# A change to a kernel

A Trainium2 kernel in raw Bass. Each change is traced through the code before it is run; then its result is given, and at the end why.

## The inputs

From the reference program:

~~~python
kernel_name = 'mk_vit_tower_d2_tok_img768_r4_172b73'
~~~

The reference program's inputs, by name, type and shape:

~~~text
x: float32 [128, 3, 64, 64]
L0_tok_ln_gamma: float32 [3840]
L0_tok_ln_beta: float32 [3840]
L0_tok_W: float32 [192, 3840]
L0_tok_b: float32 [192]
L0_attn_w_qkv: float32 [576, 192]
L0_attn_b_qkv: float32 [576]
L0_attn_w_proj: float32 [192, 192]
L0_attn_b_proj: float32 [192]
L0_ffn_gate_w: float32 [192, 4]
L0_ffn_gate_b: float32 [4]
L0_ffn_gate_center: float32 [4]
L0_ffn_w1: float32 [4, 192, 768]
L0_ffn_b1: float32 [4, 768]
L0_ffn_w2: float32 [4, 768, 192]
L0_ffn_b2: float32 [4, 192]
L1_attn_w_key: float32 [512, 192]
L1_attn_w_value: float32 [512, 192]
L1_attn_w_query: float32 [512, 192]
L1_attn_w_gate: float32 [8, 192]
L1_attn_w_out: float32 [192, 512]
L1_ffn_w_fc: float32 [192, 6144]
L1_ffn_w_proj: float32 [6144, 192]
L1_ffn_w_gate: float32 [192, 8]
~~~

## The kernel

This version passes the check below. Parts that the changes do not touch are left out, as marked.

~~~python
from contextlib import ExitStack
import concourse.bass as bass
from concourse import mybir
F32 = mybir.dt.float32
BF16 = mybir.dt.bfloat16
I32 = mybir.dt.int32
I16 = mybir.dt.int16
U32 = mybir.dt.uint32
ALU = mybir.AluOpType
ACT = mybir.ActivationFunctionType
AX = mybir.AxisListType
IMGS, CH, SIDE = 128, 3, 64
PATCH = 16
GRID = SIDE // PATCH
NTOK = GRID * GRID
TOKS = IMGS * NTOK
# ... lines 17 to 46 left out
TOK_ROWS = (0, 3, 1, 2)
# ... lines 48 to 60 left out
def build(nc, x_strips, x_blocks, tok_w, tok_w_un, tok_gb, tok_b, consts, qkv_w, qkv_b, proj_w, proj_b,
          gate0_w, gate0_b, ffn0_a, ffn0_b, ffn0_2, ffn0_b2, lin_q, lin_kT, lin_vT, lin_oT, lin_gT,
          gate1_w, ffn1_a, ffn1_b, ffn1_2, rows0, rows1, made0, made1, out):
    with ExitStack() as ctx:
# ... lines 65 to 67 left out
        def sem(name):
            if name not in sems:
                sems[name] = ctx.enter_context(nc.semaphore(name))
            return sems[name]
        cst = sb("cst", [128, C_END])
        h = sb("h", [128, NTOK, DIM])
        xn = sb("xn", [128, NTOK, DIM])
# ... lines 75 to 77 left out
        stat = sb("stat", [128, 512])
# ... lines 79 to 98 left out
        at = 0
# ... lines 100 to 131 left out
        F1 = dict(n=1, E=E1, sel=2, tiles=TILES1, rows=K1, w1a=ffn1_a, w1b=ffn1_b, w2=view(0, [E1 * HCH * DIM]),
                  seg=C_SEG + E0 * 16, src=rows1, made=made1)
        F0 = dict(n=0, E=E0, sel=1, tiles=TILES0, rows=K1 + 1, w1a=ffn0_a, w1b=ffn0_b, w2=view(f0_at, [E0 * HCH * DIM]),
# ... lines 135 to 144 left out
        gate_neg = [[sb(f"gate{n}_neg{c}", [rows, E]) for c, rows in enumerate((128, K1))] for n, E in enumerate((E0, E1))]
# ... lines 146 to 153 left out
        xnf = xn[:].rearrange("p a b -> p (a b)")
# ... lines 155 to 160 left out
        at = E1 * HCH * DIM
# ... lines 162 to 234 left out
        def tok_ps(t):
            return sum_ps(f"y{t // GRID}", t % GRID)
# ... lines 237 to 264 left out
        def _(sp):
# ... lines 266 to 291 left out
            for tile, part, row, n in QKV_TILES:
                sp.dma_start(wnat[part:part + n, tile, :], qkv_w[row:row + n, :]).then_inc(sem("wnat_in"), 16)
                col = 128 * tile + part
                sp.dma_start(wT1[K1:K1 + 1, col:col + n], qkv_b[:, row:row + n]).then_inc(sem("bias_in"), 16)
# ... lines 296 to 309 left out
            def rows_out(F):
                for i in range(4):
                    sp.wait_ge(sem("xn_act"), 4 * (1 + F["n"]) + i + 1)
                    sp.dma_start(F["src"].rearrange("(b t) c -> b t c", t=NTOK)[:, 4 * i:4 * i + 4, :],
                                 xn[:, 4 * i:4 * i + 4, :]).then_inc(sem(f"rows_out{F['n']}"), 16)
# ... lines 315 to 421 left out
        def _(act):
# ... lines 423 to 443 left out
            def norms(stage, i):
                for t in (4 * i + 2, 4 * i + 3):
                    ins = act.activation(xn[:, t, :], h[:, t, :], ACT.Identity, bias=stat[:, 480 + t:481 + t], scale=stat[:, 464 + t:465 + t])
                ins.then_inc(sem("xn_act"), 1)
            def all_norms(n):
                act.wait_ge(sem("near_xn"), 5 + 2 * n)
                for i in range(4):
                    for t in range(4 * i, 4 * i + 4):
                        ins = act.activation(xn[:, t, :], h[:, t, :], ACT.Identity, bias=stat[:, 480 + t:481 + t], scale=stat[:, 464 + t:465 + t])
                    ins.then_inc(sem("xn_act"), 1)
            def first_norms(n):
                act.wait_ge(sem("near_xn"), n + 1)
                norms(0, TOK_ROWS[n])
            def turned(n):
                i = TOK_ROWS[n]
                act.wait_ge(sem("xT_ps"), n + 1)
                for x, rws, off in ((xT0, slice(0, 128), 0), (xT1, slice(0, K1), 1)):
                    if n < 3 or off == 0:
                        act.activation(of_row(x[rws], i), ps[rws, TURN_AT[i] + off, :].rearrange("p (j b) -> p b j", j=4),
                                       ACT.Copy).then_inc(sem(f"xT{off}_ready"), 1)
            first_norms(0)
            first_norms(1)
            turned(0)
            turned(1)
            act.wait_ge(sem("wfq_int"), 1)
            for t in range(5):
                ins = act.activation(wnat[:, t, :], wnat[:, t, :], ACT.Copy, scale=stat[:, 80 + t:81 + t])
            ins.then_inc(sem("wfq_ready"), 1)
            act.wait_ge(sem("wT_ps"), 1)
            act.activation(wT0[:, 0:512], ps[:, 6, :], ACT.Copy)
            act.activation(wT0[:, 512:576], ps[:, 7, 0:64], ACT.Copy)
            act.activation(wT1[0:K1, 0:512], ps[0:K1, 2, :], ACT.Copy)
            act.activation(wT1[0:K1, 512:576], ps[0:K1, 3, 0:64], ACT.Copy).then_inc(sem("wT_ready"), 1)
            def transposed(stage):
                for i in range(4):
                    bank = turn_bank(stage, i)
                    act.wait_ge(sem("xT_ps"), 4 * stage + i + 1)
                    act.activation(xT0[:, 512 * i:512 * i + 512], ps[:, bank, :], ACT.Copy).then_inc(sem("xT0_ready"), 1)
                    act.activation(xT1_half(stage, i), ps[0:K1, bank + 1, :], ACT.Copy).then_inc(sem("xT1_ready"), 1)
            def queries(g, mt):
                n, i = 3 * g + QK_PARTS[g].index(mt), QK_ROWS[g]
                act.wait_ge(sem("qkv_ps"), n + 1)
                parts = slice(0, 64) if mt == 2 else slice(0, 128)
                src = qk_ps(n, parts)
                if mt == 0:
                    ins = act.activation(of_row(q0, i), src.rearrange("p (b t) -> p b t", t=4), ACT.Copy)
                elif mt == 1:
                    for x in range(4):
                        ins = act.activation(of_keys(kk0, x, i), src.rearrange("p (x a t) -> p x a t", a=2, t=4), ACT.Copy,
                                             scale=key_mask[x])
                else:
                    for odd in range(2):
                        ins = act.activation(of_pairs(q1[64 * odd:64 * odd + 64], odd)[:, :, :, 4 * i:4 * i + 4], of_pairs(src, odd), ACT.Copy)
                ins.then_inc(sem("qk_act"), 1)
            def values(start, end):
                for n in range(12 + start, 12 + end):
                    act.wait_ge(sem("qkv_ps"), n + 1)
                    act.activation(v_sb[:, 2 * (n - 12):2 * (n - 12) + 2, :],
                                   ps[:, V_BANKS[n - 12], 0:2 * DIM].rearrange("p (a b) -> p a b", a=2),
                                   ACT.Copy, scale=0.5).then_inc(sem("v_act"), 1)
            def scores(g):
                act.wait_ge(sem("s_ps"), g + 1)
                src = ps[:, 4 * (g % 2):4 * (g % 2) + 3, :].rearrange("p r (a t c) -> p a t r c", a=2, t=4)
                for odd, (dst, mask) in enumerate(((S, mask_a), (S_odd, mask_b))):
                    ins = act.activation(dst[:, 4 * g:4 * g + 4, :].rearrange("p t (r c) -> p t r c", r=3), src[:, odd], ACT.Copy, scale=mask)
                ins.then_inc(sem("s_act"), 1)
# ... lines 510 to 520 stand in the diff
            for g in range(4):
                scores(g)
            values(0, 2)
            act.wait_ge(sem("wrow_in"), 1)
            for c in range(2):
                for x, col in ((0, 69 + 16 + c), (1, 96 + c), (2, 98 + c)):
                    act.activation(wrow[:, c, x, :], ones[0:96, :], ACT.Copy, scale=stat[0:96, col:col + 1])
            act.wait_ge(sem("gate_in"), 96)
            for n in range(2):
                act.activation(gate_neg[n][0][:], gate_w0[n][:], ACT.Copy, scale=-1 / DIM)
                ins = act.activation(gate_neg[n][1][:], gate_w1[n][0:K1], ACT.Copy, scale=-1 / DIM)
            ins.then_inc(sem("wproj_ready"), 1)
            act.wait_ge(sem("scalars"), 1)
            part_of = [(slice(1536 * x, 1536 * x + 1536), slice(96 * x, 96 * x + 96)) for x in range(2)]
            Sh = Ee[:, 1536:3072]
            act.activation(Sh, Sh, ACT.Identity, bias=stat[:, 10:11], scale=stat[:, 504:505]).then_inc(sem("lev_act"), 1)
            values(2, 4)
            v_rows = v_sb.rearrange("p t (h d) -> p (t h) d", h=HEADS)
            def on_diagonal(j, part):
                act.wait_ge(sem("r_ready"), 1)
                b = part_of[part][1]
                act.activation(vbd[:, b, j, :], v_rows[:, b], ACT.Copy, scale=stat[:, 244 + j:245 + j]).then_inc(sem("v_act"), 1)
            def powers(part):
                act.wait_ge(sem("q_ready"), part + 1)
                act.activation(half_ps[part].bitcast(I32), nq[:, part_of[part][0]], ACT.Copy,
                               scale=8388608.0, bias=157.0 * 8388608.0).then_inc(sem("power_ready"), 1)
            def squares(part):
                c = part_of[part][0]
                act.wait_ge(sem("r_ready"), part + 2)
                act.activation(Ee[:, c], dist[:, c], ACT.Square, scale=-1.0, bias=stat[:, 506:507]).then_inc(sem("power_ready"), 1)
            def guess(part):
                act.wait_ge(sem("exp_int"), part + 1)
                link(act.activation(half_ps[part], Ee[:, part_of[part][0]], ACT.Ln, scale=2.0 ** -30))
                act.activation(half_ps[part], half_ps[part], ACT.Exp, scale=-1.0).then_inc(sem("guess"), 1)
            def thirds(part):
                act.wait_ge(sem("ratio"), part + 1)
                c = part_of[part][0]
                act.activation(Ee[:, c], Ee[:, c].bitcast(I32), ACT.Copy, scale=4 / 3).then_inc(sem("thirds"), 1)
            values(4, 6)
            act.wait_ge(sem("v_act"), 3)
            powers(0)
            squares(0)
            values(6, 8)
            act.wait_ge(sem("v_act"), 8)
            powers(1)
# ... lines 566 to 635 left out
            act.wait_ge(sem("near_xn"), 6)
# ... lines 637 to 656 left out
        def _(pe):
            def keep_clock(count, bank=7):
                for _ in range(count):
                    pe.transpose(ps[:, bank, 0:128], ones, ident)
            def transposes(i):
                pe.wait_ge(sem("xn_ready"), i + 1)
                pe.wait_ge(sem("xn_act"), i + 1)
                row = TOK_ROWS[i]
                bank = TURN_AT[row]
                if i == 1:
                    pe.wait_ge(sem("xT0_ready"), 1)
                    pe.wait_ge(sem("xT1_ready"), 1)
                for j in range(4):
                    pe.transpose(ps[:, bank, 128 * j:128 * j + 128], xn[:, 4 * row + j, 0:128], ident)
                for j in range(4):
                    mm = pe.transpose(ps[0:K1, bank + 1, 128 * j:128 * j + 128], xn[:, 4 * row + j, 128:DIM], ident)
                mm.then_inc(sem("xT_ps"), 1)
            def turn_rows(stage, i, ready):
                pe.wait_ge(sem("h_row"), ready)
                if i >= 2:
                    pe.wait_ge(sem("xT0_ready"), 4 * stage + i - 1)
                    pe.wait_ge(sem("xT1_ready"), 4 * stage + i - 1)
# ... lines 679 to 684 left out
            def logits(F, i):
# ... lines 686 to 689 left out
                pe.wait_ge(sem("xT1_ready"), 4 * (1 + 2 * n) + i + 1)
# ... lines 691 to 706 left out
            def part(name, j, strip, rows, w, b, c):
                left[name, j] -= 1
                mm = pe.matmul(sum_ps(name, j), xs[rows, strip, 2 * j + b, 128 * c:128 * c + 128], w[rows],
# ... lines 710 to 731 left out
                return mm
            for n, (name, strip, P) in enumerate((("y0", 1, 1), ("y3", 3, 0), ("m2", 2, 2), ("y1", 1, 0), ("y2", 3, 1))):
                if n < 3:
                    pe.wait_ge(sem(f"x_in{strip}"), 16)
                if name == "m2":
                    pe.wait_ge(sem("w_row"), 1)
                if name == "y1":
                    pe.wait_ge(sem("tok_bc_ready"), 1)
                if name == "y2":
                    pe.wait_ge(sem("tok_out"), 4)
                for b in COLS:
                    if n >= 3 and b in (-1, 0):
                        pe.wait_ge(sem("x_less"), 2 * (n - 3) + 1 + (b == 0))
                    if (name, b) == ("m2", 1):
                        pe.wait_ge(sem("cst_in"), 16)
                        pe.wait_ge(sem("w_sums"), 2)
                        pe.wait_ge(sem("tok_b_in"), 16)
                        pe.matmul(ps[:, 4, 0:DIM], ones, sum_g[:, 0, :], start=True, stop=True)
                        pe.matmul(ps[:, 5, 0:DIM], ones, sum_b[:, 0, :], start=True, stop=False)
                        pe.matmul(ps[:, 5, 0:DIM], ones[0:1, :], tok_b_row[:], start=False, stop=True).then_inc(sem("tok_bc_ps"), 1)
                    if (name, b) == ("y2", 1):
                        pe.wait_ge(sem("tok_out"), 8)
                        transposes(0)
                    if (name, b) == ("y2", 0):
                        transposes(1)
                    if (name, b) == ("y2", 2):
                        pe.wait_ge(sem("xT0_ready"), 2)
                        pe.wait_ge(sem("xT1_ready"), 2)
                        pe.wait_ge(sem("wfq_ready"), 1)
                        turned_weights(0, slice(0, 128))
                    for c, j in columns(b):
                        w = w_row[:, 3 * (b + 1) + c, :] if P == 2 else w_of(P, b, c)
                        mm = part(name, j, strip, slice(0, 128), w, b, c)
                mm.then_inc(sem("tok_ps"), 1)
            pe.wait_ge(sem("m2_out"), 1)
            turned_weights(1, slice(128, DIM)).then_inc(sem("wT_ps"), 1)
            pe.wait_ge(sem("wT_ready"), 1)
            pe.wait_ge(sem("bias_in"), 16 * BIASES)
            pe.wait_ge(sem("ones_row"), 1)
            def qk_free(n):
                pe.wait_ge(sem("qk_act"), n + 1)
                if qk_dve_done(n):
                    pe.wait_ge(sem("k_dve"), qk_dve_done(n))
            def qk(g):
                pe.wait_ge(sem("xT0_ready"), g + 1)
# ... lines 777 to 782 stand in the diff
                    pe.matmul(qk_ps(n, slice(0, 128)), wT0[:, w], of_row(xT0, QK_ROWS[g]), start=True, stop=False)
                    pe.matmul(qk_ps(n, slice(0, 128)), wT1[:, w], of_row(xT1[0:K1 + 1], QK_ROWS[g]), start=False,
                              stop=True).then_inc(sem("qkv_ps"), 1)
            def values(start, end):
                for n in range(start, end):
                    if n in (3, 6):
                        pe.wait_ge(sem("v_act"), n // 3)
                    if n >= 2:
                        pe.wait_ge(sem("s_act"), 3 if n < 4 else 4)
                    for u in range(2):
                        cols = slice(128 * (2 * n + u), 128 * (2 * n + u) + 128)
                        o = ps[:, V_BANKS[n], DIM * u:DIM * u + DIM]
                        pe.matmul(o, xT0[:, cols], wT0[:, 384:576], start=True, stop=False)
                        mm = pe.matmul(o, xT1[0:K1 + 1, cols], wT1[:, 384:576], start=False, stop=True)
                    mm.then_inc(sem("qkv_ps"), 1)
            def scores(g):
                if g == 0:
                    qk_free(11)
                if g >= 2:
                    pe.wait_ge(sem("s_act"), g - 1)
                for tl in range(4):
                    for j in range(4):
                        col = 128 * (4 * g + tl) + 32 * j
                        low, high, own = slice(0, 64), slice(64, 128), slice(64 * (j % 2), 64 * (j % 2) + 64)
                        for r, (rows, q, k) in enumerate(((low, q0, kk0[:, col // 32]), (high, q0, kk0[:, col // 32]), (own, q1, kk1[:, col // 64]))):
                            o = ps[32 * j:32 * j + 32, 4 * (g % 2) + r, :].rearrange("p (a t s m) -> p a t s m", a=2, t=4, s=4)[:, :, tl]
                            mm = pe.matmul(o.rearrange("p a s m -> p s a m"), q[rows, col:col + 32],
                                           k[rows].rearrange("p (s a m) -> p s a m", s=4, a=2), start=True, stop=True, skip_group_check=True)
# ... lines 811 to 818 stand in the diff
                scores(g)
            values(0, 3)
            spread(0, 0, 1)
            values(3, 8)
            pe.wait_ge(sem("wproj_ready"), 1)
            pe.wait_ge(sem("s_dve"), 4)
            pe.wait_ge(sem("v_act"), 8)
            psb = [ps[:, b, :].bitcast(BF16) for b in range(8)]
            identb = identb_sb[:]
            for c in range(2):
                pe.transpose(psb[3][:, 96 * c:96 * c + 96], wp_bf[:, c, 0:128], identb[0:96, 0:96])
                pe.transpose(psb[3][0:K1, DIM + 96 * c:DIM + 96 * c + 96], wp_bf[:, c, 128:DIM], identb[0:96, 0:96])
            for c in range(2):
                for n, o in enumerate((ps[:, 4, 0:DIM], ps[:, 4, DIM:2 * DIM], ps[:, 3, DIM:2 * DIM])):
                    pe.matmul(o[:, 96 * c:96 * c + 96], wrow[:, c, n, :], ident[0:96, 0:96], start=True, stop=True)
            for n in range(2):
                for x, (o, rows, w) in enumerate(zip(gate_ps(n), (128, K1), (gate_w0[n], gate_w1[n]))):
                    pe.matmul(o, ident[0:rows, 0:rows], w[0:rows], start=True, stop=False, skip_group_check=True)
                    pe.matmul(o, ones[:, 0:rows], gate_neg[n][0][:], start=False, stop=False, skip_group_check=True)
                    pe.matmul(o, ones[0:K1, 0:rows], gate_neg[n][1][:], start=False, stop=True, skip_group_check=True)
            pe.transpose(ps[:, 4, 400:400 + E0 * HCH], b1_rows[:], ident[0:E0 * HCH, 0:E0 * HCH]).then_inc(sem("wp_ps"), 1)
            pe.wait_ge(sem("v_act"), 8)
            for tq in range(4):
                pe.wait_ge(sem("wTr_ready"), tq + 1)
                pe.wait_ge(sem("v_act"), 12 if tq < 2 else 16)
                o = o_of(tq)
                for hd in range(HEADS):
                    for tt in range(4):
                        T = 4 * tq + tt
                        mm = pe.matmul(o[32 * tt:32 * tt + 32, 64 * hd:64 * hd + 64], wTr[:, T * HEADS + hd, :],
                                       vbd[:, T * HEADS + hd].rearrange("p j d -> p (j d)"), start=True, stop=True, skip_group_check=True)
                mm.then_inc(sem("o_ps"), 1)
            pe.wait_ge(sem("gate_out"), 1)
            pe.wait_ge(sem("o_copied"), 1)
            spread(1, 0, 1)
            pe.wait_ge(sem("aq_ready"), 1)
            pe.wait_ge(sem("o_level"), 1)
            for tq in range(4):
                if tq == 2:
                    pe.wait_ge(sem("aq_act"), 1)
                for j in range(4):
                    pe.transpose(psb[AQ_BANKS[tq]][:, 128 * j:128 * j + 128], aq[:, 4 * tq + j, 0:128], identb)
                if tq >= 2:
                    pe.wait_ge(sem("aq_act"), tq)
# ... lines 863 to 893 left out
            def experts(F):
                n, N, rows = F["n"], F["tiles"], F["rows"]
# ... lines 896 to 979 left out
            pe.wait_ge(sem("near_xn"), 6)
            pe.matmul(ps[:, 6, 384:416], ones[0:1, :], stat[0:1, 464:496], start=True, stop=True).then_inc(sem("first_ps"), 1)
            pe.wait_ge(sem("xT0_ready"), 12)
            pe.wait_ge(sem("xT1_ready"), 12)
# ... lines 984 to 1004 left out
                mm = pe.matmul(ps[32 * c:32 * c + 32, 7, 0:DIM], v0bd[:, c, :], woT[:, c, :], start=True, stop=True)
            mm.then_inc(sem("lin_ab"), 1)
            pe.wait_ge(sem("lin_a"), 1)
            for half in range(2):
                for n in range(2):
                    tb = 2 * half + n
                    pe.matmul(ps[:, 2 + tb, :], A0, xT0[:, 512 * tb:512 * tb + 512], start=True, stop=False)
                for n in range(2):
                    tb, rws = 2 * half + n, slice(64 * n, 64 * n + 64)
                    pe.matmul(ps[:, 2 + tb, :], A1[rws], xT1[rws, 512 * tb:512 * tb + 512], start=False,
                              stop=True).then_inc(sem("lin_s"), 1)
            def out_products(i):
                pe.wait_ge(sem("lin_p"), i + 1)
                for t in range(4 * i, 4 * i + 4):
                    if t >= 6 and t % 2 == 0:
                        pe.wait_ge(sem("h_row"), 2 + t // 2 - 2)
                    mm = pe.matmul(lin_ps(t), PT[:, 128 * t:128 * t + 128], Bo, start=True, stop=True)
                    if t % 2:
                        mm.then_inc(sem("lin_o"), 1)
            out_products(0)
            out_products(1)
            turn_rows(3, 0, 4)
            out_products(2)
            pe.wait_ge(sem("lin_p"), 4)
            turn_rows(3, 1, 6)
            out_products(3)
            logits(F1, 0)
            turn_rows(3, 2, 8)
            turn_rows(3, 3, 10)
            logits(F1, 1)
            logits(F1, 2)
            logits(F1, 3)
            router(F1)
            experts(F1)
        @block.vector
        def _(dve):
            steps = [0]
            def link(ins):
                steps[0] += 1
                ins.then_inc(sem("dve_step"), 1)
                dve.wait_ge(sem("dve_step"), steps[0])
            def rsqrt(y, v, a, b):
                link(dve.tensor_scalar(a.bitcast(U32), v.bitcast(U32), 1, None, ALU.logical_shift_right))
                link(dve.tensor_scalar(y.bitcast(I32), a.bitcast(I32), -1.0, float(0x5F3759DF), ALU.mult, ALU.add))
                for _ in range(3):
# ... lines 1050 to 1074 stand in the diff
                    ins = dve.bn_stats(st[:, t], h[:, t, :])
                return ins
            def layer_norms(ins):
                mv = stat[:, 384:416].rearrange("p (a b) -> p a b", a=NTOK)
                ve, a, y = (stat[:, x:x + 16] for x in (416, 432, 464))
                b = stat[:, 448:464]
                link(ins)
                for t in range(NTOK):
                    ins = dve.bn_aggr(mv[:, t], st[:, t])
                link(ins)
                link(dve.tensor_scalar(ve, mv[:, :, 1], LN_EPS, None, ALU.add))
                rsqrt(y, ve, a, b)
                dve.tensor_scalar(stat[:, 448:464], y, 1.0, None, ALU.add)
                dve.scalar_tensor_tensor(stat[:, 480:496], mv[:, :, 0], -1.0, y, ALU.mult, ALU.mult).then_inc(sem("near_xn"), 1)
            dve.wait_ge(sem("gb_in"), 16)
            for n, (P, b) in enumerate(TRIPLES):
                if not inner(b):
                    continue
                dve.wait_ge(sem("wg_scaled"), n + 1)
                rows = slice(64, 128) if P == 0 else slice(0, 64)
                for c in range(CH):
                    k, u = w_chunk(P, b) + c, 3 * b + c
                    ins = dve.scalar_tensor_tensor(wg[rows, k, :], w_un[rows, u, :], gb[rows, 24 + u:25 + u], wg[rows, k, :],
                                                   ALU.mult, ALU.add)
                ins.then_inc(sem("wg_added"), 1)
            for n in range(4):
                dve.wait_ge(sem("wg_added"), n + 1)
            dve.wait_ge(sem("wg_scaled"), len(TRIPLES))
            dve.tensor_tensor(w_row, wg[:, 0:12, :], wg[:, 12:24, :], ALU.add).then_inc(sem("w_row"), 1)
            for m in range(16):
                dve.wait_ge(sem(f"blk_in{m % 4}"), 16 * (m // 4 + 1))
                for c in range(4):
                    ins = dve.bn_stats(grid[:, 4 * m + c].rearrange("p a b -> p (a b)"), blkbuf[:, m % 4, c, :])
                ins.then_inc(sem("blk_read"), 1)
            dve.wait_ge(sem("blk_read"), 16)
            dve.wait_ge(sem("cst_in"), 16)
            away, away_sq = stat[:, 100:101], stat[:, 101:102]
            block_sum = stat[:, 288:352]
            link(dve.tensor_tensor(block_sum, grid[:, :, 0, 1], grid[:, :, 1, 1], ALU.add))
            link(dve.tensor_reduce(away, block_sum, AX.X, ALU.add))
            link(dve.tensor_scalar(away, away, -1.0 / (2 * NB * NB), None, ALU.mult))
            pixels = ones[:, 0:100].rearrange("p (a b) -> p a b", a=10)
            dve.tensor_scalar(padded[:, 0], pixels, away, 2.0, ALU.mult, ALU.mult)
            dve.tensor_scalar(padded[:, 1], pixels, away, 2.0, ALU.mult, ALU.mult)
# ... lines 1119 to 1134 left out
            ve, a, b, y, ny = (stat[:, 136 + 16 * n:152 + 16 * n] for n in range(5))
            link(dve.tensor_tensor(a, off, off, ALU.mult))
            dve.tensor_scalar(off, off, away, -1.0, ALU.subtract, ALU.mult)
            link(dve.scalar_tensor_tensor(ve, second, LN_EPS, a, ALU.add, ALU.subtract))
            rsqrt(y, ve, a, b)
            link(dve.tensor_tensor(ny, off, y, ALU.mult))
            wmx, wmn, wsc, wiv = (stat[:, 64 + 8 * n:71 + 8 * n] for n in range(4))
            def attention_weights():
                dve.tensor_reduce(wmx, wnat[:], AX.X, ALU.max)
                link(dve.tensor_reduce(wmn, wnat[:], AX.X, ALU.min, negate=True))
                link(dve.tensor_tensor(wsc, wmx, wmn, ALU.max))
                wabs, whi, wer, wlo = wmx, wmn, stat[:, 232:239], stat[:, 224:231]
                link(dve.tensor_copy(wabs, wsc))
                link(dve.tensor_scalar(wsc, wsc, 1 / 127.5, None, ALU.mult))
                def scale_error():
                    link(dve.tensor_scalar(whi.bitcast(U32), wsc.bitcast(U32), 0xFFFFF000, None, ALU.bitwise_and))
                    dve.tensor_tensor(wlo, wsc, whi, ALU.subtract)
                    link(dve.scalar_tensor_tensor(wer, whi, 127.5, wabs, ALU.mult, ALU.subtract))
                    link(dve.scalar_tensor_tensor(wer, wlo, 127.5, wer, ALU.mult, ALU.add))
                scale_error()
                link(dve.scalar_tensor_tensor(wsc, wer, -1 / 127.5, wsc, ALU.mult, ALU.add))
                scale_error()
                link(dve.scalar_tensor_tensor(wlo, wabs, 2.0 ** -18 / 127.5, wer, ALU.mult, ALU.is_ge))
                link(dve.tensor_scalar(wlo, wlo, 127.0, None, ALU.add))
                link(dve.tensor_scalar(wsc, wsc, FQ_EPS, None, ALU.max))
                link(dve.reciprocal(wiv, wsc))
                def each(ap):
                    return ap.unsqueeze(2).to_broadcast([128, 7, DIM])
                w = wnat[:]
                link(dve.tensor_tensor(w, w, each(wiv), ALU.mult))
                link(dve.scalar_tensor_tensor(w, w, -127.4999, w, ALU.is_le, ALU.subtract))
                link(dve.tensor_scalar(w, w, ROUND, ROUND, ALU.add, ALU.subtract))
                for t in range(7):
                    ins = dve.tensor_scalar(w[:, t, :], w[:, t, :], wlo[:, t:t + 1], -127.0, ALU.min, ALU.max)
                link(ins)
                dve.tensor_scalar(stat[:, 80:85], wsc[:, 0:5], -1.0, None, ALU.mult).then_inc(sem("wfq_int"), 1)
            def projection_rows():
                w = wnat[0:96, 5:7, :]
                link(dve.tensor_scalar(wp_bf[:], w, -1.0, None, ALU.mult))
                dve.wait_ge(sem("bias_in"), 16 * BIASES)
                dve.tensor_reduce(stat[0:96, 96:98], wp_bf[:], AX.X, ALU.add)
                dve.tensor_tensor(stat[0:96, 98:100], proj_b_col[:], wiv[0:96, 5:7], ALU.mult)
                link(dve.tensor_copy(identb_sb[:], ident))
                dve.memset(stat[:, 10:11], ROUND).then_inc(sem("wrow_in"), 1)
            def affine(i):
# ... lines 1180 to 1193 stand in the diff
                for odd in (1, 0):
                    dve.tensor_tensor(xs[:, strip, odd::2], xs[:, strip, odd::2], xs[:, 2, odd::2],
                                      ALU.subtract).then_inc(sem("x_less"), 1)
            above, group = rt[:, 0:9], rt[:, 16:24]
            link(dve.tensor_scalar(above, cst[:, C_TILE:C_TILE + 9], 16.0, cst[:, C_P:C_P + 1], ALU.mult, ALU.is_le))
            link(dve.tensor_tensor(group, above[:, 0:8], above[:, 1:9], ALU.subtract))
            link(dve.tensor_tensor(stat[:, 216:220], group[:, 0:4], group[:, 4:8], ALU.add))
            link(dve.tensor_scalar(stat[:, 216:220], stat[:, 216:220], HD ** -0.5, None, ALU.mult))
            dve.wait_ge(sem("tok_bc_ready"), 1)
            affine(0)
            affine(3)
            less(0, 1)
            token_row(0)
            less(1, 3)
            token_row(1)
            dve.wait_ge(sem("wnat_set"), 1)
            dve.wait_ge(sem("wnat_in"), 128)
            attention_weights()
            affine(1)
            affine(2)
            dve.wait_ge(sem("tok_ps"), 3)
            for r in (1, 2):
                for j in range(GRID):
                    t = 4 * r + j
# ... lines 1218 to 1225 stand in the diff
                parts = slice(64 * (mt - 1), 128)
                src = qk_ps(n, parts)
                for odd in range(2):
                    for x in range(4):
# ... lines 1230 to 1241 stand in the diff
            dve.wait_ge(sem("cst_in"), 16)
            dve.tensor_copy(iota_bf[:], cst[:, C_IOTA128:C_IOTA128 + 128])
            dve.tensor_copy(below_bf[:], cst[:, C_TRI:C_TRI + 128])
            dve.tensor_copy(ones_bf[:], ones)
            link(dve.tensor_scalar(stat[:, 268:270], cst[:, C_TILE:C_TILE + 2], K1 + 1.0, cst[:, C_P:C_P + 1], ALU.add, ALU.is_le))
            dve.tensor_scalar(stat[:, 268:270], stat[:, 268:270], -1.0, None, ALU.mult)
            dve.tensor_scalar(stat[:, 510:512].bitcast(I32), cst[:, C_PA:C_PA + 2], 2139095040.0, None, ALU.mult)
            link(dve.tensor_scalar(stat[:, 248:253], cst[:, C_TILE:C_TILE + 5], 32.0, cst[:, C_P:C_P + 1], ALU.mult, ALU.is_le))
            dve.tensor_tensor(stat[:, 264:268], stat[:, 248:252], stat[:, 249:253], ALU.subtract)
            projection_rows()
            def scores(g):
                dve.wait_ge(sem("s_act"), g + 1)
                quarter = slice(768 * g, 768 * g + 768)
                even, odd = (x.rearrange("p t c -> p (t c)")[:, quarter] for x in (S, S_odd))
                dve.tensor_tensor_reduce(even, even, odd, 1.0, 3e38, ALU.add, ALU.min,
                                         stat[:, 256 + g:257 + g]).then_inc(sem("s_dve"), 1)
                dve.wait_ge(sem("s_dve"), g + 1)
                ins = dve.tensor_reduce(rmax[:, 48 * g:48 * g + 48], S[:, 4 * g:4 * g + 4, :].rearrange("p t (s m) -> p (t s) m", m=16),
                                        AX.X, ALU.max)
                if g == 3:
                    link(ins)
            for g in range(4):
                scores(g)
            def level_scalars(n, tops, cols, bank, turn_bank, meanwhile=None):
                dve.tensor_reduce(stat[:, 0:1], tops, AX.X, ALU.max)
                dve.tensor_reduce(stat[:, 1:2], stat[:, 256:256 + cols], AX.X, ALU.max if n else ALU.min,
                                  negate=(n == 0)).then_inc(sem("mm_ready"), 1)
                if meanwhile:
                    meanwhile()
                dve.wait_ge(sem("mmT_ps"), n + 1)
                link(dve.tensor_reduce(stat[0:2, 2:3], ps[0:2, turn_bank, 384:512], AX.X, ALU.max))
                dve.tensor_scalar(stat[0:2, 4:6], ident[0:2, 0:2], stat[0:2, 2:3], None, ALU.mult).then_inc(sem("mm_diag"), 1)
                dve.wait_ge(sem("mm_ps"), n + 1)
                link(dve.tensor_copy(stat[:, 12:14], ps[:, bank, 384:386]))
                link(dve.tensor_tensor(stat[:, 6:7], stat[:, 12:13], stat[:, 13:14], ALU.add))
                link(dve.tensor_scalar(stat[:, 6:7], stat[:, 6:7], 1 / 15, FQ_EPS, ALU.mult, ALU.max))
                link(dve.reciprocal(stat[:, 7:8], stat[:, 6:7]))
                link(dve.tensor_scalar(stat[:, 8:9], stat[:, 13:14], stat[:, 7:8], ROUND, ALU.mult, ALU.add))
                if n < 2:
                    dve.tensor_scalar(ninv, stat[:, 7:8], -1.0, None, ALU.mult)
                    dve.tensor_scalar(stat[:, 505:506], stat[:, 8:9], -1.0, 15.0, ALU.mult, ALU.add).then_inc(sem("scalars"), 1)
                else:
                    link(dve.tensor_scalar(stat[:, 9:10], stat[:, 8:9], -1.0, ROUND + 15, ALU.mult, ALU.add))
                    dve.tensor_scalar(stat[:, 14:15], stat[:, 9:10], ROUND, None, ALU.add).then_inc(sem("scalars"), 1)
# ... lines 1286 to 1297 left out
            link(dve.tensor_scalar(fl, raw, ROUND, ROUND, ALU.add, ALU.subtract))
            link(dve.tensor_tensor(gt, fl, raw, ALU.is_gt))
            link(dve.tensor_tensor(fl, fl, gt, ALU.subtract))
# ... lines 1301 to 1307 left out
            link(dve.tensor_tensor(k_sq, stat[:, 508:509], k_sq, ALU.subtract))
# ... lines 1309 to 1311 left out
            def rows(ap):
# ... lines 1313 to 1316 left out
            def quotients(part):
                c = part_of[part][0]
                d = dist[:, c]
                link(dve.scalar_tensor_tensor(rows(d), rows(Ee[:, c]), near_zero, across(rmin, part), ALU.max, ALU.subtract))
# ... lines 1321 to 1323 left out
            def exponentials(part):
# ... lines 1325 to 1328 left out
                link(dve.tensor_reduce(rsum[:, b], rows(Ee[:, c]), AX.X, ALU.add))
            def ratios(part):
# ... lines 1331 to 1333 left out
                link(dve.scalar_tensor_tensor(R, R, 2.0, half_ps[part], ALU.subtract, ALU.mult))
                dve.scalar_tensor_tensor(rows(R.bitcast(I32)), rows(R), -2.0 ** -30, across(rsum, part), ALU.mult,
                                         ALU.mult).then_inc(sem("ratio"), 1)
            def weights(part):
                R = rows(Ee[:, part_of[part][0]])
# ... lines 1339 to 1381 left out
            row, top = pbc[r3, 1, :], low[r3, 0, 0:96].bitcast(BF16)
            link(dve.tensor_scalar(stat[:, 14:15], from_top, -1.0, ROUND, ALU.mult, ALU.subtract))
            link(dve.tensor_scalar(row, ps[r3, 4, DIM:2 * DIM], stat[r3, 14:15], None, ALU.mult))
            link(dve.scalar_tensor_tensor(row, ps[r3, 3, DIM:2 * DIM], ninv[r3], row, ALU.mult, ALU.add))
            for u in range(2):
                link(dve.tensor_copy(top, row))
                link(dve.scalar_tensor_tensor(row, top, stat[r3, 268 + u:269 + u], row, ALU.mult, ALU.add))
            dve.tensor_copy(wpT1[r3, :], row).then_inc(sem("wp_ready"), 1)
# ... lines 1390 to 1407 left out
            for c in range(2):
                half = flat(pp[:, 8 * c:8 * c + 8])
                if c == 0:
                    link(dve.tensor_scalar(half, half, inv, ROUND, ALU.mult, ALU.add))
                    link(dve.tensor_scalar(half, half, stat[:, 14:15], ROUND, ALU.min, ALU.subtract))
# ... lines 1413 to 1418 left out
            def choose(oh, p, most, ge, idx, E):
# ... lines 1420 to 1424 left out
                return dve.scalar_tensor_tensor(oh, iota, 8.0, idx.unsqueeze(2).to_broadcast([128, NTOK, E]),
                                                ALU.subtract, ALU.is_equal)
            def route(F):
# ... lines 1428 to 1447 left out
                if n:
                    dve.tensor_tensor(d16, c16, a16, ALU.subtract).then_inc(sem("soft_in"), 1)
# ... lines 1450 to 1458 left out
                link(dve.scalar_tensor_tensor(first, nti, ROUND + E, nt, ALU.add, ALU.subtract))
                dve.tensor_tensor(ahead, first, cst[:, C_IOTA:C_IOTA + E], ALU.subtract)
                link(dve.tensor_tensor(inc, inc, sums, ALU.subtract))
# ... lines 1462 to 1471 left out
                link(dve.tensor_scalar(tile, tile, ROUND, ROUND, ALU.add, ALU.subtract))
# ... lines 1473 to 1484 left out
                col, row, g = (rt[:, 256 + 40 * x:256 + 40 * x + N] for x in range(3))
# ... lines 1486 to 1489 left out
                link(dve.tensor_tensor(row, ps[:, 7, N:2 * N], g, ALU.mult))
                link(dve.scalar_tensor_tensor(row, row, float(per), col, ALU.mult, ALU.add))
                dve.tensor_scalar(from_i[:, 0:N], row, 1.0 / sel, 0.0, ALU.mult, ALU.max).then_inc(sem("places"), 1)
# ... lines 1493 to 1502 left out
                link(dve.scalar_tensor_tensor(none, row, -0.75, dump, ALU.is_lt, ALU.mult))
                dve.scalar_tensor_tensor(to_i[:, 0:N], row, 0.5 * n, none, ALU.add, ALU.add).then_inc(sem("places"), 1)
# ... lines 1505 to 1509 left out
            def copies(F):
                n, N = F["n"], F["tiles"]
                def turned(k, u):
                    dve.wait_ge(sem(f"x_ps{n}"), k + 1)
                    at_least(dve, sem(f"a_ps{n}"), 2 * k - 10)
                    dve.tensor_copy(sT[:, u, 0:128], ps[:, 0, 0:128])
                    dve.tensor_copy(sT[0:64, u, 128:256], ps[0:64, 0, 128:256])
                    dve.tensor_copy(sT[64:128, u, 128:256], ps[0:64, 0, 128:256]).then_inc(sem(f"x_out{n}"), 1)
# ... lines 1518 to 1527 left out
                def step(k, u, j):
                    for b in range(3):
                        if not isinstance(k, int) or k + 3 + b < N:
                            turned(k + 3 + b, (u + 3 + b) % 6)
# ... lines 1532 to 1536 left out
                for k in range(3):
                    turned(k, k)
# ... lines 1539 to 1542 left out
            dve.wait_ge(sem("near_xn"), 5)
# ... lines 1544 to 1565 left out
            dve.wait_ge(sem("xT1_ready"), 12)
# ... lines 1567 to 1577 left out
            dve.wait_ge(sem("near_xn"), 6)
# ... lines 1579 to 1611 left out
            dve.wait_ge(sem("near_xn"), 7)
# ... lines 1613 to 1691 left out
def kernel(**inputs):
# ... lines 1693 to 1696 left out
    args = {n: nc.dram_tensor(n, a.shape, F32, kind="ExternalInput").ap() for n, a in arrays.items()}
    args["out"] = nc.dram_tensor("out", (IMGS, NTOK, DIM), F32, kind="ExternalOutput").ap()
    for n, tiles in enumerate((TILES0, TILES1)):
        args[f"rows{n}"] = nc.dram_tensor(f"rows{n}", (TOKS, DIM), F32).ap()
        args[f"made{n}"] = nc.dram_tensor(f"made{n}", ((n + 1) * TOKS + 128 * tiles, DIM), F32).ap()
# ... lines 1702 to 1704 left out
~~~

## The check

Each version is built for the chip and then run in the instruction-level simulator with its race detector on. The run must end, and the outputs must be finite and agree with the reference within bounds. A version can fail by a data race, a semaphore race, a deadlock, NaN or inf, wrong values, a read of memory that it has not written, or a refusal by the build. The simulator fills memory that was never written with NaN and refuses most reads of bytes that still belong to an earlier tile. The race detector takes semaphore waits and drains, with what follows from them, as order. Queue order serves between TensorE's matmuls and transposes, except in the row-tile case below; on another engine it does not order a compute instruction's write after an earlier compute instruction's read, whatever the distance. It also counts as data races, when nothing orders them, two engines on one PSUM bank and 32-partition quadrant, reads included; two matmuls from different row tiles of one tiling mode into one bank and quadrant; and two Pool instructions in which different Q7 cores both read or both write the same 16 partitions, the cores being counted from each operand's start partition. A wait on an engine's compute instruction covers its earlier compute instructions. Most reads of SBUF or PSUM bytes last written under another tensor's name are refused, padding included.

## Change 1, to the kernel above

~~~diff
--- before.py
+++ after.py
@@ -510,11 +510,12 @@
             for mt in range(3):
                 queries(0, mt)
             first_norms(2)
-            for mt in range(3):
+            first_norms(3)
+            queries(1, 0)
+            turned(2)
+            turned(3)
+            for mt in (1, 2):
                 queries(1, mt)
-            turned(2)
-            first_norms(3)
-            turned(3)
             for g in (2, 3):
                 for mt in QK_PARTS[g]:
                     queries(g, mt)
@@ -777,6 +778,9 @@
                 pe.wait_ge(sem("xT1_ready"), g + 1)
                 for at, mt in enumerate(QK_PARTS[g]):
                     n = 3 * g + at
+                    if n == 5:
+                        transposes(2)
+                        transposes(3)
                     if n >= 4:
                         qk_free(n - 4)
                     w = slice(128 * mt, 128 * mt + 128)
@@ -811,8 +815,6 @@
                 mm.then_inc(sem("s_ps"), 1)
             qk(0)
             qk(1)
-            transposes(2)
-            transposes(3)
             qk(2)
             qk(3)
             for g in range(4):
@@ -1050,25 +1052,28 @@
                     link(dve.scalar_tensor_tensor(a, y, -0.5, y, ALU.mult, ALU.mult))
                     link(dve.tensor_tensor(b, a, v, ALU.mult))
                     link(dve.scalar_tensor_tensor(y, b, 1.5, y, ALU.add, ALU.mult))
-            def layer_norm(i):
-                st = stat[:, 16:40].rearrange("p (a b) -> p a b", a=4)
-                mv = stat[:, 40:48].rearrange("p (a b) -> p a b", a=4)
-                for j in range(4):
+            def layer_norm(i, rows=1):
+                n = 4 * rows
+                at = 16 if rows == 1 else 288
+                st = stat[:, at:at + 6 * n].rearrange("p (a b) -> p a b", a=n)
+                mv = stat[:, at + 6 * n:at + 8 * n].rearrange("p (a b) -> p a b", a=n)
+                for j in range(n):
                     ins = dve.bn_stats(st[:, j], h[:, 4 * i + j, :])
                 link(ins)
-                for j in range(4):
+                for j in range(n):
                     ins = dve.bn_aggr(mv[:, j], st[:, j])
                 link(ins)
-                ve, a, b = (stat[:, 48 + 4 * n:52 + 4 * n] for n in range(3))
-                y = stat[:, 464 + 4 * i:468 + 4 * i]
+                ve, a, b = (stat[:, at + x * n:at + (x + 1) * n] for x in (8, 9, 10))
+                y = stat[:, 464 + 4 * i:464 + 4 * i + n]
                 link(dve.tensor_scalar(ve, mv[:, :, 1], LN_EPS, None, ALU.add))
                 rsqrt(y, ve, a, b)
-                dve.scalar_tensor_tensor(stat[:, 480 + 4 * i:484 + 4 * i], mv[:, :, 0], -1.0, y, ALU.mult,
-                                         ALU.mult).then_inc(sem("near_xn"), 1)
-                for j in range(2):
-                    ins = dve.tensor_scalar(xn[:, 4 * i + j, :], h[:, 4 * i + j, :], mv[:, j, 0:1], y[:, j:j + 1],
-                                            ALU.subtract, ALU.mult)
-                ins.then_inc(sem("xn_ready"), 1)
+                dve.scalar_tensor_tensor(stat[:, 480 + 4 * i:480 + 4 * i + n], mv[:, :, 0], -1.0, y, ALU.mult,
+                                         ALU.mult).then_inc(sem("near_xn"), rows)
+                for row in range(0, n, 4):
+                    for j in (row, row + 1):
+                        ins = dve.tensor_scalar(xn[:, 4 * i + j, :], h[:, 4 * i + j, :], mv[:, j, 0:1], y[:, j:j + 1],
+                                                ALU.subtract, ALU.mult)
+                    ins.then_inc(sem("xn_ready"), 1)
             st = stat[:, 288:384].rearrange("p (a b) -> p a b", a=NTOK)
             def ln_stats(start, end):
                 for t in range(start, end):
@@ -1180,14 +1185,15 @@
                 for t in range(4 * i, 4 * i + 4):
                     ins = dve.scalar_tensor_tensor(h[:, t, :], tok_bc[:, 0, :], ny[:, t:t + 1], tok_bc[:, 1, :], ALU.mult, ALU.add)
                 link(ins)
-            def token_row(n):
-                i = TOK_ROWS[n]
-                dve.wait_ge(sem("tok_ps"), n + 1 + n // 2)
-                for t in range(4 * i, 4 * i + 4):
-                    ins = dve.scalar_tensor_tensor(h[:, t, :], tok_ps(t), y[:, t:t + 1], h[:, t, :], ALU.mult, ALU.add)
-                    ins.then_inc(sem("tok_out"), 1)
-                dve.wait_ge(sem("tok_out"), 4 * n + 4)
-                layer_norm(i)
+            def token_row(n, count=1):
+                for k in range(n, n + count):
+                    i = TOK_ROWS[k]
+                    dve.wait_ge(sem("tok_ps"), k + 1 + k // 2)
+                    for t in range(4 * i, 4 * i + 4):
+                        ins = dve.scalar_tensor_tensor(h[:, t, :], tok_ps(t), y[:, t:t + 1], h[:, t, :], ALU.mult, ALU.add)
+                        ins.then_inc(sem("tok_out"), 1)
+                dve.wait_ge(sem("tok_out"), 4 * (n + count))
+                layer_norm(TOK_ROWS[n], count)
             def less(n, strip):
                 dve.wait_ge(sem("tok_ps"), n + 1)
                 dve.wait_ge(sem("x_in2"), 16)
@@ -1218,8 +1224,7 @@
                     ins = dve.scalar_tensor_tensor(h[:, t, :], sum_ps("m2", j), y[:, t:t + 1], h[:, t, :], ALU.mult, ALU.add)
             ins.then_inc(sem("m2_out"), 1)
             dve.wait_ge(sem("m2_out"), 1)
-            token_row(2)
-            token_row(3)
+            token_row(2, 2)
             def keys(g, mt):
                 n, i = 3 * g + QK_PARTS[g].index(mt), QK_ROWS[g]
                 dve.wait_ge(sem("qkv_ps"), n + 1)
@@ -1230,12 +1235,12 @@
                         ins = dve.tensor_scalar(of_keys(kk1[64 * odd:64 * odd + 64], x, i), of_pairs(src, odd), key_mask[x][parts], None, ALU.mult)
                 ins.then_inc(sem("k_dve"), 1)
             keys(0, 2)
-            keys(1, 2)
             dve.wait_ge(sem("xT_ps"), 4)
+            dve.wait_ge(sem("xT1_ready"), 3)
             i = TOK_ROWS[3]
             dve.tensor_copy(of_row(xT1[0:K1], i), ps[0:K1, TURN_AT[i] + 1, :].rearrange("p (j b) -> p b j", j=4)
                             ).then_inc(sem("xT1_ready"), 1)
-            for g in (2, 3):
+            for g in (1, 2, 3):
                 keys(g, 2)
             dve.wait_ge(sem("gate_in"), 96)
             dve.tensor_tensor(gate_b[:], gate_b[:], gate_c[:], ALU.subtract)
~~~

### Trace

1. The hunks in order.
   - ACT: `first_norms(3)` moves up, then `queries(1, 0)`, `turned(2)`, `turned(3)`, `queries(1, 1)` and `queries(1, 2)`. Touches xn, xT0, xT1, `xn_act`, `qk_act`.
   - PE `qk`: `transposes(2)` and `transposes(3)` sit before n = 5 instead of after `qk(1)`. Touches TURN_AT banks and `xT_ps`.
   - PE: the two old calls go.
   - DVE `layer_norm(i, rows)`: widths scale, `at` is 16 or 288, and `near_xn` rises by `rows`.
   - DVE `token_row(n, count)`: one norm for several rows, `tok_out` total 4*(n+count).
   - DVE: `token_row(2, 2)` replaces two calls.
   - DVE: `keys(1, 2)` moves behind the xT1 copy, which gains a wait on `xT1_ready` 3.

2. Layout of `layer_norm`. With rows = 1, at = 16 and n = 4: st 16:40, mv 40:48, ve 48:52, a 52:56, b 56:60, exactly the old columns. With rows = 2, at = 288 and n = 8: st 288:336, mv 336:352, ve 352:360, a 360:368, b 368:376. With i = 1, y is 468:476 and the bias columns are 484:492. All fit in stat's 512 columns and none overlap.

3. Does 288:376 hold live data? `block_sum` is 288:352, and its printed reader is the linked `tensor_reduce` into `away`. A link waits for completion on `dve_step`, so those reads end long before. The token statistics ve..ny lie at 136:216 and remain outside. `st = stat[:, 288:384]` is used by the later `ln_stats`, behind many links that also cover the last reads of mv. Lines 1119 to 1134 are left out and may use nearby columns, but they run earlier on the same queue with links following.

4. Are the row indices right? TOK_ROWS is (0, 3, 1, 2), so k = 2 handles row 1 (tokens 4..7) and k = 3 row 2 (8..11). `h[:, 4 * i + j, :]` with i = 1 and j = 0..7 reads tokens 4..11, contiguous. xn is written for j = 0, 1 (tokens 4, 5), then j = 4, 5 (8, 9); ACT norms write 6, 7 and 10, 11. Every token has one writer.

5. Counts. k = 2 waits `tok_ps` 2+1+1 = 4, k = 3 waits 3+1+1 = 5; there are five increments. `tok_out` is 8 after two rows, 16 after four, and the final wait is 4*(2+2) = 16, so h is landed before `bn_stats`. `near_xn` goes 1, 2, then 4; `first_norms(2)` needs 3 and `first_norms(3)` needs 4. Later waits of 5, 6 and 7 still match `layer_norms`. `xn_ready` reaches 3 and 4 by two separate increments.

6. Is `then_inc(sem("near_xn"), rows)` with 2 legal? The Trainium skill's top page gives compute semaphores an increment of 1 beside 16 for DMA. Its wording reads as the ordinary compute step in contrast to the DMA rule. No printed line of the passing kernel uses 2 on a compute instruction, so nothing printed closes this; a residual risk remains, without a known refusal.

7. Deadlock run. PE reaches n = 3 after `xT0_ready` and `xT1_ready` 2, then n = 4 after `qk_act` 1 from `queries(0, 0)`. `transposes(2)` needs `xn_act` 3: ACT gets there after queries(0, *), which need n = 0..2 only. `transposes(3)` needs `xn_act` 4 from `first_norms(3)`, whose input needs only `tok_ps` 5. n = 5 then needs `qk_free(1)`, `qk_act` 2, already met; a possible `k_dve` 1 comes from `keys(0, 2)`, still ahead of the DVE's new waits.
   ACT's `queries(1, 0)` waits for at most `qkv_ps` 6, and PE issues n = 5 without needing ACT beyond that point. `turned(2)` and `turned(3)` see `xT_ps` 3 and 4.
   DVE then has `xT_ps` 4 and `xT1_ready` 3 and copies to reach 4. `keys(1, 2)` follows, giving `k_dve` 2. PE at n = 9 wants `xT0_ready` 4, `xT1_ready` 4, and `qk_free(5)`: all arrive. No cycle.

8. Is `xT1_ready` a semaphore race, with ACT and DVE both raising it? Formerly `xn_act` 4 came after `turned(2)` on ACT, so `xT_ps` 4 implied three increments. The moved `first_norms(3)` removes that implication. `dve.wait_ge(sem("xT1_ready"), 3)` restores it, and `turned(3)` raises only xT0 because of `if n < 3 or off == 0`. PE's wait of 3 in `qk(2)` is thus met by ACT alone.

9. PSUM: `transposes(3)` formerly started after `turned(2)` and queries(1, *) had been read. Does TURN_AT[2] share banks with either? TURN_AT and sum_ps lie in left-out lines. The printed waits allow an inference. Weights pass through 6, 7, 2 and 3; y1 starts after `tok_bc_ready`, which frees 4 and 5; y2 starts after row 0's `tok_out` 4. qk starts without waiting for rows 1 and 2 to leave y1 and y2, so its four rotating slots must avoid those four banks.
   Old `transposes(2)` ran alongside queries(1, *), so it already avoided slots 3, 0 and 1. `qk(2)` starts on `xT0_ready` 3, before `turned(3)`, and overwrites slots 2, 3 and 0, so two consecutive TURN_AT[2] banks cannot come from the qk slots. That leaves y1's pair and y2's pair for rows 1 and 2. If each row uses its own pair, `xn_ready` 3 and 4 order the reuse. A shared pair cannot be excluded by a printed line, but the verdict does not rest on it.

10. Readers of the turned banks. ACT `turned(3)` reads TURN_AT[2] while DVE reads TURN_AT[2]+1: different banks. DVE's `xT1_ready` 3 also puts it after ACT's last xT1 read. `queries(g, 2)` uses partitions 0:64 and `keys` 64:128, different quadrants of a shared bank, and the PSUM page counts collisions by bank and quadrant. `scores(0)` writes banks 0..2 after `qk(3)` has waited for both xT counts of 4 and after `qk_free(11)`.

11. SBUF order of xT. `turned(2)` writes row 1 while n = 5 reads row QK_ROWS[1], a row already published by the count of 2. `qk(2)` and `qk(3)` wait for 3 and 4. No new overlap follows.

12. Weighing: arithmetic, counts and waiting order hold. The riskiest new access is DVE's xT1 copy and increment, now free of ACT's old ordering; `dve.wait_ge(sem("xT1_ready"), 3)` closes it. Residual doubts are a hidden shared turn bank (a race) and the increment of 2. The forecast is that the version passes.

Verdict before the run: it passes the check (chance of passing: 79 in 100).

### Result

The version passed the check. It also gave the right result on a Trainium2 chip.

## Why change 1 passed

A near version failed with a semaphore race:

~~~text
SemaphoreRace: PE (I-3473) waits for semaphore $178 xT1_ready >= 3, which can be met by Activation (I-1763) (incremented it to 3) and also by DVE (I-7508) (incremented it to 4): on hardware the wait may pass after either.
~~~

From that version to this one:

~~~diff
--- before.py
+++ after.py
@@ -1237,4 +1237,5 @@
             keys(0, 2)
             dve.wait_ge(sem("xT_ps"), 4)
+            dve.wait_ge(sem("xT1_ready"), 3)
             i = TOK_ROWS[3]
             dve.tensor_copy(of_row(xT1[0:K1], i), ps[0:K1, TURN_AT[i] + 1, :].rearrange("p (j b) -> p b j", j=4)
~~~

`xT1_ready` is raised by two engines. In `turned(n)`, `if n < 3 or off == 0` leaves ACT three increments; DVE adds the fourth after its `tensor_copy` into xT1. PE's `qk(2)` waits for 3 and needs ACT's third, the row written by `turned(2)`.

In the passing kernel `first_norms(3)` stood behind `turned(2)` on ACT. `transposes(3)` waits for `xn_act` 4, so DVE's wait for `xT_ps` 4 already implied ACT's third increment. The change puts `first_norms(3)` ahead of `turned(2)`; `xT_ps` can now reach 4 while `turned(2)` is still pending.

The line that keeps order is `dve.wait_ge(sem("xT1_ready"), 3)`. DVE cannot raise the semaphore until ACT has raised it three times, so only ACT can meet PE's wait. It cannot block: `turned(2)` needs `xT_ps` 3 and ACT, not DVE's copy.

The near version differs by that line alone. Its message names a PE wait for `xT1_ready >= 3` that Activation or DVE can meet. The rule behind this message: an increment that a wait does not count, but that can also meet it in place of a counted one, must be ordered after the wait or after the increments that the wait counts. On a chip the count alone would not show that `turned(2)` had landed. The full version also gave the right result on a chip; the near version there is not run.

The trace in hindsight. Step 8 decided it: it found the lost `xn_act` implication, the new wait that replaces it and PE's wait of 3, as the message confirms. Two phrases are false. One is step 10's "ACT's last xT1 read": that ACT instruction in `turned(2)` writes xT1 and reads PSUM. The other is step 9's "the verdict does not rest on it": `transposes(3)` no longer waits for `turned(2)`, so a bank pair shared by rows 1 and 2 would have been a race, as step 12 itself says.

Step 9 rested on left-out bank definitions and inferred the turn banks; step 11 used `QK_ROWS`, also left out. The pass settles in the simulator that no shared bank raced. Step 6's doubt over the increment of 2 is settled: the build took it and the chip run was right.

To carry over. When a reordering lets work on one engine start earlier, check each semaphore raised by two engines: whether the later engine's increment was ordered only by the old position, and whether an explicit wait now restores that order.
